# A change to a kernel

A Trainium2 kernel in raw Bass. Each change is traced through the code before it is run; then its result is given, and at the end why.

## The inputs

The reference program's inputs, by name, type and shape:

~~~text
r_user_rep: float32 [512, 512]
r_indices: int32 [512, 50]
L0_rec_item_embeddings: float32 [12500, 512]
L0_rec_W_fuse: float32 [1024, 512]
L0_rec_b_fuse: float32 [512]
L0_rec_W_proj: float32 [512, 12500]
L0_rec_b_proj: float32 [12500]
~~~

## The kernel

This version passes the check below. Parts that the changes do not touch are left out, as marked.

~~~python
from contextlib import ExitStack
import concourse.bass as bass
from concourse import mybir
P = 128
F32 = mybir.dt.float32
F32R = mybir.dt.float32r
BF16 = mybir.dt.bfloat16
I32 = mybir.dt.int32
ALU = mybir.AluOpType
ACT = mybir.ActivationFunctionType
AX_X = mybir.AxisListType.X
TILES = 4
HK = 4
CHUNK = 500
RESIDENT = 7
ROUNDS = 9
UNITS = 7
SLOTS = (11, 11, 17, 17)
LISTING = 2
LISTED = 7
SORTED = 24
RING = 9
USES = tuple(n + (t < LISTING) for t, n in enumerate(SLOTS))
START = tuple(sum(USES[:t]) for t in range(TILES))
HOME_AT = (2, 2, 2, 2)
LAPS_AT = (9, 8, 7, 7)
DVE_FIRST = 7
PE_FIRST = SLOTS[0] - DVE_FIRST
# ... lines 29 to 39 stand in the diff
    K = indices.shape[1] // TILES
    V = table.shape[0]
    CHUNKS = V // CHUNK
    LAST = V - 1
    COLUMNS = SORTED + K
    assert B == TILES * P and H == HK * P and V % CHUNK == 0 and CHUNKS == RESIDENT + 2 * ROUNDS
    assert max(SLOTS) + 2 < SORTED < K and AHEAD + 2 * (RESIDENT - 1) == SLOTS[-1] and SLOTS[0] + 2 + LISTED <= SORTED
# ... lines 47 to 49 left out
    out_dram = out.rearrange("(t p) v -> t p v", p=P)
    out_pairs = out.rearrange("(q s p) v -> s p q v", q=2, s=2, p=P)
    with ExitStack() as ctx:
        def sb(name, shape, dt=F32):
            return ctx.enter_context(nc.sbuf_tensor(name, shape, dt))
        def sem(name):
            return ctx.enter_context(nc.semaphore(name))
        w_hi = sb("w_hi", [P, 2 * UNITS, 2, CHUNK], F32R)
        w_lo = sb("w_lo", [P, 2 * UNITS, 2, CHUNK], F32R)
        w_raw = sb("w_raw", [P, 2, HK, CHUNK])
# ... lines 60 to 65 left out
        raws = [w_raw[:, 0, :, :], w_raw[:, 1, :, :]] + [
            early[:, a, :, :].rearrange("p k n -> p (k n)")[:, 0:HK * CHUNK].rearrange("p (k n) -> p k n", n=CHUNK)
            for a in range(2)]
        out_sb = sb("out_sb", [P, OUT_SLOTS, CHUNK])
        key_left = sb("key_left", [P, 2, K])
        key_sorted = sb("key_sorted", [P, SORTED])
        mask = sb("mask", [P, TILES, SORTED])
# ... lines 73 to 78 left out
        laps_i = sb("laps_i", [1, TILES], I32)
        n_left = sb("n_left", [P, TILES])
        too_many = sb("too_many", [P, LISTING])
        offset = sb("offset", [P, LISTING])
# ... lines 83 to 88 stand in the diff
            def fb(name, shape, dt=F32):
                return first.enter_context(nc.sbuf_tensor(name, shape, dt))
            w0_hi = fb("w0_hi", [P, HK, CHUNK], F32R)
            w0_lo = fb("w0_lo", [P, HK, CHUNK], F32R)
            ring = fb("ring", [P, RING, H])
            home = fb("home", [P, H])
            total = fb("total", [P, H])
            last_rows = fb("last_rows", [P, H])
            wf_ret = fb("wf_ret", [P, HK, H])
            ret_t = fb("ret_t", [P, HK, P])
        with ExitStack() as lists:
            def lb(name, shape):
                return lists.enter_context(nc.sbuf_tensor(name, shape, BF16))
            spots = lb("spots", [P, LISTING, LISTED, P])
# ... lines 103 to 105 left out
            listing = lb("listing", [P, LISTING, LISTED, 4])
            spot = lb("spot", [P, LISTING, LISTED + 1])
            counts_b = lb("counts_b", [P, TILES])
            extras = lb("extras", [P, LISTING])
            ones = lb("ones", [P, 2])
        part_out = sb("part_out", [P, 2, 2, CHUNK])
        odd_sum = sb("odd_sum", [P, 2, CHUNK])
        first_bias = sb("first_bias", [P, 2, CHUNK])
# ... lines 114 to 117 left out
        t_sums = sb("t_sums", [P, 2, 2, CHUNK])
        kept_sums = [f_sum[:, :, 0:CHUNK], odd_sum[:, :, :]]
        pair_bias = [[t[:, j, 0:CHUNK] for j in range(2)] for t in (
            first_bias, s_sum[:, :, :].rearrange("p (a b) n -> p a (b n)", a=2))]
        pair_out = [part_out[:, 0, :, :], part_out[:, 1, :, :], out_sb[:, 0:2, :]]
        pairs_ps = [ctx.enter_context(nc.psum_tensor(f"pair{i}", [P, 2, 512], F32)) for i in range(4)]
        banks = [pairs_ps[i // 2][:, i % 2, :] for i in range(8)]
        idx = out_sb[:, 0, 0:TILES * K].bitcast(I32)
        key = out_sb[:, 0, TILES * K:2 * TILES * K]
        flags = out_sb[:, 1, 0:TILES * K]
        bias_rows = total[:, 0:CHUNK]
        bias_split = f_lo[:, TILES - 1, :, :].rearrange("p k n -> p (k n)")[:, 0:CHUNK]
        bias_pick = f_hi[:, TILES - 1, 0, 0:RESIDENT]
        kept = [ret_t[:, k, :] for k in range(HK)] + [out_sb[:, 2, j * P:(j + 1) * P] for j in range(2)]
        places = out_sb[:, 2, 2 * P:3 * P]
        places_i = ring[:, RING - 1, 0:P].bitcast(I32)
        fused_ps = banks[0:HK]
        total_ps = banks[4]
        wide_ps = banks[5:8]
        first_ps = wide_ps[2]
        offset_ps = wide_ps[0][:, 0:2 * LISTING]
# ... lines 139 to 144 stand in the diff
        wf_user_landed = [sem(f"wf_user_landed{k}") for k in range(HK)]
        wf_ret_landed = sem("wf_ret_landed")
        last_landed = sem("last_landed")
        bf_landed = sem("bf_landed")
        bias_rows_landed = sem("bias_rows_landed")
        bias_hi_ready = sem("bias_hi_ready")
        bias_lo_ready = sem("bias_lo_ready")
        w_landed = [[sem(f"w_landed{e}_{h}") for h in range(2)] for e in range(4)]
        bias_landed = [sem(f"bias_landed{c}") for c in range(RESIDENT)]
        out_stored = [sem(f"out_stored{s}") for s in range(OUT_SLOTS)]
        slot_landed = [sem(f"slot_landed{p}") for p in range(RING)]
# ... lines 156 to 161 left out
        packed = sem("packed")
# ... lines 163 to 169 left out
        dve_step = sem("dve_step")
# ... lines 171 to 175 left out
        n_left_ready = sem("n_left_ready")
        mask_ready = sem("mask_ready")
        kept_ready = sem("kept_ready")
        added = sem("added")
        home_added = sem("home_added")
        last_added = sem("last_added")
        slot_summed = sem("slot_summed")
        late_summed = sem("late_summed")
        user_fused = sem("user_fused")
        ret_turned = sem("ret_turned")
# ... lines 186 to 192 left out
        copied = sem("copied")
        seeded = sem("seeded")
# ... lines 195 to 214 left out
        pair_stored = [sem(f"pair_stored{s}") for s in range(OUT_SLOTS)]
        def raw_of(c):
            return c % 4
        def raw_uses(c):
            return c // 4 + 1
        def chunk_unit(of, c, k):
            if c == 0:
                return (w0_hi, w0_lo)[of][:, k:k + 2, :]
            return (w_hi, w_lo)[of][:, 2 * (c - 1) + k // 2, :, :]
        def chunk_rows(of, c, k):
            if c == 0:
                return (w0_hi, w0_lo)[of][:, k, :]
            return (w_hi, w_lo)[of][:, 2 * (c - 1) + k // 2, k % 2, :]
# ... lines 228 to 232 left out
            return raws[pair_raw(i, j)][:, 2 * k:2 * k + 2, :]
        def unit_place(i, u):
            return (2 * (RESIDENT - 1) + UNITS * (i % 2) + u) % (2 * UNITS)
        def unit(of, i, u):
# ... lines 237 to 242 stand in the diff
        def units_made(i, u):
            return UNITS * i + u + 1
        def pair_loads(i):
            return i // 2 + 1
        def static(t):
            return SLOTS[t] + 1
        def place(t, i):
            return (START[t] + i) % RING
        def slot_uses(t, i):
            return (START[t] + i) // RING + 1
        def last_add(t):
            return SLOTS[t] - 1 - PE_LAST if t == 1 else SLOTS[t] - 1
# ... lines 255 to 274 stand in the diff
                      .then_inc(w_landed[raw_of(c)][h], 16)
            def load_bias(c):
                sp.dma_start(bias[:, BIAS_AT[c]:BIAS_AT[c] + 1, 0:CHUNK],
                             bp_dram[:, c * CHUNK:(c + 1) * CHUNK].unsqueeze(1).to_broadcast([P, 1, CHUNK]))\
                  .then_inc(bias_landed[c], 16)
            def store(t, c):
                g = group_of(t, c)
                wait_copied(sp, g)
                sp.dma_start(out_dram[t, :, c * CHUNK:(c + 1) * CHUNK], out_sb[:, g % OUT_SLOTS, :])\
                  .then_inc(out_stored[g % OUT_SLOTS], 16)
            sp.dma_start(idx[:, 0:K], indices[:, 0:K]).then_inc(first_idx_landed, 16)
            for k in range(HK):
                sp.dma_start(wf_user[:, k, :], wf_dram[0, :, k, :]).then_inc(wf_user_landed[k], 16)
# ... lines 288 to 293 stand in the diff
                sp.dma_start(bias_rows[row:row + RESIDENT, :],
# ... lines 295 to 311 stand in the diff
                    load_bias(c)
            def load_block(i, k, j):
                sp.dma_start(b_block(i, k, j), w_proj[pair_chunk(i, j), :, 2 * k:2 * k + 2, :])\
# ... lines 315 to 319 left out
            def load_pair_bias(i):
                for j in range(2):
                    c = pair_chunk(i, j)
                    sp.dma_start(pair_bias[i % 2][j].unsqueeze(1),
                                 bp_dram[:, c * CHUNK:(c + 1) * CHUNK].unsqueeze(1).to_broadcast([P, 1, CHUNK]))\
                      .then_inc(pair_bias_landed[i % 2][j], 16)
            def store_pair(i, n):
# ... lines 327 to 329 left out
                sp.wait_ge(pair_evacuated, e + 1)
                sp.dma_start(out_pairs[half, :, :, c * CHUNK:(c + 1) * CHUNK], pair_out[e % OUT_SLOTS])\
                  .then_inc(pair_stored[e % OUT_SLOTS], 16)
# ... lines 333 to 338 left out
            sp.wait_ge(seeded, 2 * RESIDENT + 2)
            load_block(1, 0, 0)
            for c in range(RESIDENT):
                if c == 1:
                    sp.wait_ge(projected, group_of(TILES - 1, 0) + 1)
                    load_pair_bias(0)
                store(3, c)
                if c == 1:
                    sp.wait_ge(seeded, 2 * RESIDENT + 5)
# ... lines 348 to 350 left out
                if c == 4:
                    sp.wait_ge(seeded, 3 * RESIDENT)
                    load_block(1, 1, 1)
            sp.wait_ge(s_lo_ready, 2)
            load_pair_bias(1)
            for i in range(ROUNDS):
                if i + 2 < ROUNDS:
                    sp.wait_ge(unit_lo, units_made(i, B22))
# ... lines 359 to 367 left out
            for q in range(2):
                sp.wait_ge(last_evacuated, q + 1)
                c = CHUNKS - 1
                sp.dma_start(out_dram[2 * q, :, c * CHUNK:(c + 1) * CHUNK], pair_out[(4 * ROUNDS - 1) % OUT_SLOTS][:, q, :])\
                  .then_inc(last_stored, 16)
            for s in range(OUT_SLOTS):
                sp.wait_ge(out_stored[s], 16 * len(range(s, TILES * RESIDENT, OUT_SLOTS)))
                sp.wait_ge(pair_stored[s], 16 * len(range(s, 4 * ROUNDS - 1, OUT_SLOTS)))
            sp.wait_ge(last_stored, 32)
        @block.gpsimd
        def _(pool):
            nc.gpsimd.memset(ident[:], 0.0).then_inc(zeroed, 1)
            nc.gpsimd.memset(rows[:, :, COLUMNS:COLUMNS + 1], 0).then_inc(padded, 1)
            nc.gpsimd.memset(total[:], 0.0).then_inc(total_zeroed, 1)
# ... lines 382 to 384 left out
            nc.gpsimd.affine_select(out=ident[:], in_=ident[:], compare_op=ALU.not_equal, fill=1.0, base=0,
# ... lines 386 to 390 left out
            def place_free(t, i):
                q = START[t] + i - RING
                if q < 0:
# ... lines 394 to 402 stand in the diff
                else:
                    pool.wait_ge(added, adds_done(u, j))
            def gather_home(t):
                if t:
                    pool.wait_ge(home_added, t)
                gather(home[:], rows[:, t, 0:1]).then_inc(home_landed[t], 16)
            def more_laps(t):
# ... lines 410 to 412 left out
                laps = pool.value_load(laps_i[0:1, t:t + 1], min_val=2, max_val=COLUMNS - SLOTS[t])
                with pool.Fori(1, laps) as lap:
# ... lines 415 to 417 left out
                    gather(home[:], lap_row[:, t:t + 1], compute_op=ALU.add).then_inc(home_landed[t], 16)
            for t in range(TILES):
                for i in range(USES[t]):
                    if t == 0 and (i == 0 or (i + 1) % 8 == 0):
                        pool.wait_ge(rows_ready, (i + 1) // 8 + 1)
                    elif i == 0:
# ... lines 424 to 428 left out
                    if i == SLOTS[t]:
# ... lines 430 to 432 left out
                    gather(ring[:, place(t, i), :], list_row[:, t:t + 1] if i == SLOTS[t] else rows[:, t, i + 1:i + 2],
                           **skip).then_inc(slot_landed[place(t, i)], 16)
        @block.scalar
        def _(act):
            for k in range(HK):
                act.dma_start(user_t[:, k, :], user_dram[k]).then_inc(user_landed[k], 16)
            def split_hi(c, halves=(0, 1)):
                for h in halves:
                    act.wait_ge(w_landed[raw_of(c)][h], 16 * raw_uses(c))
                    nc.scalar.copy(chunk_unit(0, c, 2 * h), raws[raw_of(c)][:, 2 * h:2 * h + 2, :])\
                      .then_inc(hi_ready, 1)
            def keep(i):
                nc.scalar.activation(kept[i], ident[:], ACT.Copy, scale=mask[:, 0, DVE_FIRST + i + 1:DVE_FIRST + i + 2])\
                  .then_inc(kept_ready, 1)
            def mean(t):
                act.wait_ge(ret_turned, t + 1)
# ... lines 449 to 451 left out
                    nc.scalar.mul(ret_t[:, k, :], turn_bank(t)[:, k * P:(k + 1) * P], 1.0 / K).then_inc(ret_ready, 1)
            def share_last(t):
                act.wait_ge(n_left_ready, 1)
# ... lines 455 to 461 stand in the diff
                for n in parts:
                    act.wait_ge(fused, HK * t + n + 1)
                    nc.scalar.activation(f_hi[:, t, n, :], fused_ps[n][:, t * P:(t + 1) * P], ACT.Identity,
                                         bias=bf_col[:, n:n + 1]).then_inc(f_hi_ready, 1)
            def keep_last(j):
                act.wait_ge(mask_ready, 2)
                act.wait_ge(fused, HK)
                nc.scalar.activation(ret_t[:, j, :], ident[:], ACT.Copy,
                                     scale=mask[:, 1, last_add(1) + j + 2:last_add(1) + j + 3]).then_inc(kept_ready, 1)
            def copy_out(t, c):
                g = group_of(t, c)
                act.wait_ge(projected, g + 1)
                if g >= OUT_SLOTS:
# ... lines 475 to 489 stand in the diff
            act.wait_ge(ident_ready, 1)
            nc.scalar.copy(ident_b[:], ident[:]).then_inc(ident_b_ready, 1)
            act.wait_ge(mask_ready, 1)
            for i in range(PE_FIRST):
                keep(i)
            nc.scalar.copy(bias_pick, ident[:, 0:RESIDENT]).then_inc(bias_hi_ready, 1)
# ... lines 496 to 537 stand in the diff
            copy_out(1, RESIDENT - 1)
            fused_hi(2, (0, 1))
            seed(2, 1)
            fused_hi(2, (2, 3))
            seed(2, 2)
            for c in range(RESIDENT - 3):
                copy_out(2, c)
                seed(2, c + 3)
            copy_out(2, RESIDENT - 3)
# ... lines 547 to 550 left out
            def unit_hi_of(i, u):
                if u in (B11, B21):
                    act.wait_ge(pair_landed[pair_raw(i, 0)][u == B21], 16 * pair_loads(i))
                elif u == B22:
# ... lines 555 to 557 left out
                if i < 2:
                    if unit_place(i, u) < 2 * (RESIDENT - 1):
                        act.wait_ge(projected, group_of(TILES - 1, 1 + unit_place(i, u) // 2) + 1)
                elif u in (B21,):
                    act.wait_ge(c_done, i - 1)
                elif u in (T1, B22):
# ... lines 564 to 567 left out
            def keep_sum(i, n):
# ... lines 569 to 571 left out
                elif n == 2:
                    act.wait_ge(pair_evacuated, 4 * i + 1)
                elif n == 0 and i:
                    act.wait_ge(pair_evacuated, 4 * (i - 1) + 2)
                nc.scalar.copy(kept_sums[n % 2], a_ps[i % 2][:, :, 0:CHUNK]).then_inc(sum_kept, 1)
            def seed_b(i):
# ... lines 578 to 582 left out
                nc.scalar.copy(b_ps[:, :, 0:CHUNK], pair_bias[i % 2][1].unsqueeze(1).to_broadcast([P, 2, CHUNK]))\
                  .then_inc(b_seeded, 1)
            def seed_c(i):
# ... lines 586 to 590 left out
                nc.scalar.copy(c_ps[:, :, 0:CHUNK], pair_bias[i % 2][0].unsqueeze(1).to_broadcast([P, 2, CHUNK]))\
                  .then_inc(c_seeded, 1)
            unit_hi_of(0, B11)
            copy_out(2, RESIDENT - 2)
            seed(3, 0)
            mean(3)
            copy_out(2, RESIDENT - 1)
            fused_hi(3, (0, 1))
            seed(3, 1)
            fused_hi(3, (2, 3))
            seed(3, 2)
            s_hi_of(0)
            copy_out(3, 0)
            seed(3, 3)
            s_hi_of(1)
            copy_out(3, 1)
            seed(3, 4)
            unit_hi_of(0, T2)
            unit_hi_of(0, B21)
            copy_out(3, 2)
# ... lines 611 to 650 left out
        def _(dve):
# ... lines 652 to 656 left out
            def keys(a, b):
                here, raw = key[:, a:b], idx[:, a:b]
# ... lines 659 to 661 left out
            def number():
# ... lines 663 to 669 left out
                for t in range(LISTING):
                    m = nc.vector.tensor_copy(listing[:, t, :, 2], token[:].to_broadcast([P, LISTED]))
                then(m)
            def key_of(t):
                return key[:, t * K:(t + 1) * K] if t < LISTING else rows[:, t, SORTED:COLUMNS].bitcast(F32)
            def sort(t):
                src = key_of(t)
                for n in range(SORTED // 8):
                    top = key_sorted[:, 8 * n:8 * n + 8]
                    then(nc.vector.max(top, src))
                    if t == 0:
                        nc.vector.tensor_scalar(rows[:, t, 8 * n:8 * n + 8], top, -1.0, None, ALU.mult)\
# ... lines 682 to 685 left out
                if t:
                    nc.vector.tensor_scalar(rows[:, t, 0:SORTED], key_sorted[:], -1.0, None, ALU.mult)\
                      .then_inc(rows_ready, 1)
                nc.vector.tensor_scalar(mask[:, t, :], key_sorted[:], -float(LAST), None, ALU.is_gt)\
                  .then_inc(mask_ready, 1)
                nc.vector.tensor_scalar(lap_row[:, t:t + 1], key_sorted[:, static(t):static(t) + 1], -1.0, None, ALU.mult)\
                  .then_inc(lap_row_set[t], 1)
                if t < LISTING:
                    later_keys = key_sorted[:, static(t) + 1:static(t) + 1 + LISTED]
                    then(nc.vector.tensor_scalar(listing[:, t, :, 0], later_keys, -1.0, -float(LAST), ALU.mult, ALU.add))
                    then(nc.vector.scalar_tensor_tensor(listing[:, t, :, 1], later_keys, float(LAST),
                                                        listing[:, t, :, 0], ALU.add, ALU.add))
                nc.vector.tensor_scalar(rows[:, t, SORTED:COLUMNS], src, -1.0, None, ALU.mult)\
# ... lines 699 to 702 left out
            def count():
                then(nc.vector.tensor_scalar(flags, key[:], -float(LAST), None, ALU.is_gt))
                then(nc.vector.tensor_reduce(n_inner[:], flags.rearrange("p (t k) -> p t k", k=K), AX_X, ALU.add))
                nc.vector.tensor_copy(counts_b[:], n_inner[:]).then_inc(counted, 1)
                nc.vector.tensor_scalar(extras[:], n_inner[:, 0:LISTING], -float(static(0) + 1), 0.0, ALU.add, ALU.max)\
                  .then_inc(counted, 1)
                then(nc.vector.tensor_copy(rows[:, LISTING:TILES, SORTED:COLUMNS].bitcast(F32),
                                           key[:, LISTING * K:TILES * K].rearrange("p (t k) -> p t k", k=K)))
            def count_columns():
                first, rest = most[:, 0:LISTING], most[:, LISTING:TILES]
# ... lines 713 to 715 left out
                nc.vector.tensor_scalar(over[:, 0, LISTING:TILES], rest, base + 0.5, float(SORTED - base),
                                        ALU.is_gt, ALU.mult)
                then(nc.vector.tensor_scalar(over[:, 0, 0:LISTING], first, static(0) + 1 + LISTED + 0.5, None, ALU.is_gt))
                nc.vector.tensor_scalar(over[:, 1, LISTING:TILES], rest, SORTED + 0.5, float(K), ALU.is_gt, ALU.mult)
                then(nc.vector.scalar_tensor_tensor(too_many[:], offset_ps[:, LISTING:2 * LISTING], P + 0.5,
                                                    over[:, 0, 0:LISTING], ALU.is_gt, ALU.max))
                nc.vector.scalar_tensor_tensor(offset[:], too_many[:], FAR, offset_ps[:, 0:LISTING], ALU.mult, ALU.add)
                nc.vector.tensor_scalar(first, too_many[:], float(COLUMNS - static(0) - 1), float(static(0) + 1),
                                        ALU.mult, ALU.add)
                then(nc.vector.scalar_tensor_tensor(rest, over[:, 0, LISTING:TILES], float(base),
                                                    over[:, 1, LISTING:TILES], ALU.add, ALU.add))
                nc.vector.tensor_scalar(laps_i[:, 0:LISTING], most[0:1, 0:LISTING], float(SLOTS[0]), None, ALU.subtract)\
                  .then_inc(laps_ready, 1)
                nc.vector.tensor_scalar(laps_i[:, LISTING:TILES], most[0:1, LISTING:TILES], float(SLOTS[-1]), None,
                                        ALU.subtract).then_inc(laps_ready, 1)
            def count_left():
                then(nc.vector.tensor_tensor(taken[:, 1, :], n_inner[:], most[:], ALU.min))
                then(nc.vector.tensor_scalar(taken[:, 0, :], n_inner[:], 1.0, None, ALU.max))
                for a, b in ((0, LISTING), (LISTING, TILES)):
                    m = nc.vector.scalar_tensor_tensor(taken[:, 1, a:b], taken[:, 1, a:b], float(static(a)),
                                                       taken[:, 0, a:b], ALU.max, ALU.subtract)
# ... lines 737 to 744 stand in the diff
                nc.vector.tensor_tensor(spots[:, t, :, :], places_b[:].unsqueeze(1).to_broadcast([P, LISTED, P]),
                                        spot[:, t, 0:LISTED].unsqueeze(2).to_broadcast([P, LISTED, P]), ALU.is_equal)\
                  .then_inc(spots_ready, 1)
            def list_rows(t):
                dve.wait_ge(packed, t + 1)
                then(nc.vector.tensor_copy(list_sum[:, t, :], list_ps[:, t, :]))
                nc.vector.scalar_tensor_tensor(list_row[:, t:t + 1], list_sum[:, t, 0:1], float(LAST), list_sum[:, t, 1:2],
                                               ALU.add, ALU.subtract).then_inc(listed, 1)
            def list_taken(t):
                if t:
                    dve.wait_ge(fused, HK)
                nc.vector.tensor_scalar(ret_t[:, PE_LAST, :] if t else kept[PE_FIRST], places, list_sum[:, t, 2:3],
                                        None, ALU.is_equal).then_inc(list_kept, 1)
# ... lines 758 to 766 stand in the diff
                    dve.wait_ge(home_added, t + 1)
                else:
                    dve.wait_ge(added, adds_done(t, i - 1))
                if i == last_add(t):
# ... lines 771 to 788 stand in the diff
                      .then_inc(lap_row_set[t], 1)
                dve.wait_ge(home_landed[t], laps * 16)
                nc.vector.tensor_tensor(total_ps[:] if t else total[:], total_ps[:], home[:], ALU.add).then_inc(home_added, 1)
            def split_lo(c, halves=(0, 1)):
                for h in halves:
                    dve.wait_ge(hi_ready, 2 * c + h + 1)
                    raw, hi, lo = raws[raw_of(c)], chunk_unit(0, c, 2 * h), chunk_unit(1, c, 2 * h)
                    for k in range(2):
                        m = nc.vector.tensor_tensor(lo[:, k, :], raw[:, 2 * h + k, :], hi[:, k, :].bitcast(F32),
                                                    ALU.subtract)
                    m.then_inc(lo_ready, 1)
            def bias_lo():
                dve.wait_ge(bias_hi_ready, 3)
                nc.vector.tensor_tensor(bias_split[LO_ROW:LO_ROW + RESIDENT, :], bias_rows[LO_ROW:LO_ROW + RESIDENT, :],
                                        bias_split[LO_ROW:LO_ROW + RESIDENT, :].bitcast(F32), ALU.subtract)\
                  .then_inc(bias_lo_ready, 1)
            def fused_lo(t, parts=range(HK)):
                for n in parts:
                    dve.wait_ge(f_hi_ready, HK * t + n + 1)
                    nc.vector.scalar_tensor_tensor(f_lo[:, t, n, :], fused_ps[n][:, t * P:(t + 1) * P],
                                                   bf_col[:, n:n + 1], f_hi[:, t, n, :].bitcast(F32),
                                                   ALU.add, ALU.subtract).then_inc(f_ready, 1)
            def add_pair(t, i):
                add(t, i)
                add(t, i + 1)
            def f_of(a, k):
                return f_sum[:, a, 2 * k * P:2 * (k + 1) * P]
            def f_total(q):
                dve.wait_ge(f_ready, HK * (2 * q + 2))
                if q == 0:
                    dve.wait_ge(ret_turned, TILES)
                nc.vector.tensor_tensor(f_sum[:, :, :].rearrange("p a n -> p (a n)"),
                                        f_hi[:, 2 * q:2 * q + 2, :, :].rearrange("p t k n -> p (t k n)").bitcast(F32),
                                        f_lo[:, 2 * q:2 * q + 2, :, :].rearrange("p t k n -> p (t k n)").bitcast(F32),
                                        ALU.add).then_inc(f_summed, 1)
            def s_start(q):
# ... lines 825 to 827 left out
                nc.vector.tensor_tensor(s_sum[:, 0, :], f_of(1, 0), f_of(1, 1), ALU.add).then_inc(s_step, 1)
# ... lines 829 to 841 left out
            def t_sum(i, n):
                here, there = [t_sums[:, x, :, :] for x in range(2)]
                if n == 1:
# ... lines 845 to 848 left out
                    m = nc.vector.tensor_tensor(here, b_block(i, 0, 1), b_block(i, 0, 0), ALU.subtract)
                elif n == 2:
# ... lines 851 to 854 left out
                    m = nc.vector.tensor_tensor(there, b_block(i, 1, 1), here, ALU.subtract)
                elif n == 3:
# ... lines 857 to 866 left out
            def evacuate_pair(i, n):
# ... lines 868 to 872 left out
                elif n == 1:
# ... lines 874 to 876 left out
                elif n == 2:
                    dve.wait_ge(a_done, 4 * i + 4)
                    ps, with_it = a_ps[i % 2], pair_bias[i % 2][0].unsqueeze(1).to_broadcast([P, 2, CHUNK])
# ... lines 880 to 882 left out
                if e >= OUT_SLOTS:
                    dve.wait_ge(pair_stored[e % OUT_SLOTS], 16 * (e // OUT_SLOTS))
                elif e == 2:
                    for s in range(2):
# ... lines 887 to 892 stand in the diff
            sort(0)
            dve.wait_ge(idx_landed, 16)
            keys(K, TILES * K)
            count()
            sort(1)
# ... lines 898 to 923 stand in the diff
            add(1, 2)
            add(1, 3)
            split_lo(3)
            add(1, 4)
            add(1, 5)
            split_lo(4)
            add(1, 6)
            add(1, 7)
# ... lines 932 to 947 stand in the diff
                        add(t + 1, AHEAD + 2 * c)
                        add(t + 1, AHEAD + 2 * c + 1)
                        if AHEAD + 2 * c + 1 == HOME_AFTER[t + 1]:
# ... lines 951 to 953 left out
                    elif t == 1:
# ... lines 955 to 957 left out
                if t == 1:
                    fused_lo(2)
                    add_pair(3, 2)
                    add(3, 4)
# ... lines 962 to 1016 left out
            dve.wait_ge(pair_stored[e % OUT_SLOTS], 16 * (e // OUT_SLOTS))
            for q in range(2):
                dve.wait_ge(last_done, q + 1)
                nc.vector.tensor_tensor(pair_out[e % OUT_SLOTS][:, q, :], b_ps[:, q, 0:CHUNK], kept_sums[1][:, q, :],
                                        ALU.add).then_inc(last_evacuated, 1)
        @block.tensor
        def _(pe):
# ... lines 1024 to 1029 left out
                return m
            def sum_in(rows_in, taken, first=False, last=False, ps=first_ps):
                for k in range(HK):
                    m = nc.tensor.matmul(ps[:, k * P:(k + 1) * P], rows_in[:, k * P:(k + 1) * P], taken,
# ... lines 1034 to 1040 stand in the diff
                        pe.wait_ge(kept_ready, PE_FIRST + j + 1)
                    else:
                        pe.wait_ge(list_kept, 2)
                    pe.wait_ge(slot_landed[place(1, i)], 16 * slot_uses(1, i))
                    sum_in(ring[:, place(1, i), :], ret_t[:, j, :], first=(j == 0), ps=turn_bank(1)).then_inc(late_summed, 1)
            def turn_sum(t):
                if t == 1:
                    turn_slots()
# ... lines 1049 to 1055 stand in the diff
                m.then_inc(ret_turned, 1)
            def fuse(t):
                if t == 0:
                    pe.wait_ge(wf_ret_landed, 16)
                for n in range(HK):
                    for k in range(HK):
                        if n == 0:
                            pe.wait_ge(ret_ready, HK * t + k + 1)
                        m = nc.tensor.matmul(fused_ps[n][:, t * P:(t + 1) * P], wf_ret[:, k, n * P:(n + 1) * P],
                                             ret_t[:, k, :], start=False, stop=(k == HK - 1), skip_group_check=True)
                    m.then_inc(fused, 1)
            def project(t, c, ps, first=False, halfway=None, on_bias=False):
                for k in range(HK):
# ... lines 1069 to 1072 left out
                    if first:
                        pe.wait_ge(f_ready, HK * t + k + 1)
                    hi, lo = chunk_rows(0, c, k), chunk_rows(1, c, k)
                    for f, w in ((f_hi, hi), (f_hi, lo), (f_lo, hi)):
                        m = nc.tensor.matmul(ps[:, 0:CHUNK], f[:, t, k, :], w, start=False,
                                             stop=(f is f_lo and k == HK - 1), skip_group_check=on_bias)
                m.then_inc(projected, 1)
# ... lines 1080 to 1086 stand in the diff
                    pe.wait_ge(bias_lo_ready, 1)
                    pe.wait_ge(listed, LISTING)
                if t == 0:
                    nc.tensor.matmul(group_bank(t, c)[:, 0:CHUNK],
                                     bias_pick[:, c:c + 1].to_broadcast([P, P]),
                                     bias_split, start=True, stop=False)
                project(t, c, group_bank(t, c), first=(c == 0), halfway=halfway, on_bias=(t > 0))
            def sum_slot(i):
                if i < SLOTS[0]:
                    pe.wait_ge(kept_ready, i - DVE_FIRST + 1)
# ... lines 1097 to 1109 stand in the diff
            pe.wait_ge(counted, 2)
            for t in range(TILES):
                nc.tensor.matmul(first_ps[:, t * P:(t + 1) * P], counts_b[:, t:t + 1].to_broadcast([P, P]), ident_b[:],
                                 start=True, stop=True)
            pe.wait_ge(places_ready, 2)
            nc.tensor.matmul(offset_ps[:, 0:LISTING], later[:], extras[:], start=True, stop=True)
            nc.tensor.matmul(offset_ps[:, LISTING:2 * LISTING], ones[:, 0:1].to_broadcast([P, P]), extras[:],
# ... lines 1117 to 1134 stand in the diff
                    if halfway is not None:
                        fuse(halfway)
            def block_product(i, u, ps, rows_of, start=False, stop=False, pairs=range(2)):
                pe.wait_ge(unit_lo, units_made(i, u))
                for q in pairs:
                    for k in range(2):
                        f, f_rest = rows_of(q, k)
                        hi, lo = unit(0, i, u)[:, k, :], unit(1, i, u)[:, k, :]
                        nc.tensor.matmul(ps[:, q, 0:CHUNK], f, hi, start=start and k == 0, stop=False,
                                         skip_group_check=True)
                        nc.tensor.matmul(ps[:, q, 0:CHUNK], f, lo, start=False, stop=False, skip_group_check=True)
                        m = nc.tensor.matmul(ps[:, q, 0:CHUNK], f_rest, hi, start=False, stop=stop and k == 1,
# ... lines 1147 to 1152 left out
            wait_copied(pe, group_of(TILES - 1, RESIDENT - 4))
            for i in range(ROUNDS):
# ... lines 1155 to 1157 left out
                elif i >= 2:
# ... lines 1159 to 1163 left out
                else:
                    project_resident(TILES - 1, RESIDENT - 1)
# ... lines 1166 to 1179 left out
def kernel(**inputs):
# ... lines 1181 to 1187 left out
    laid = {
# ... lines 1189 to 1194 left out
        "w_proj": w_proj.reshape(HK, P, -1, CHUNK).transpose(2, 1, 0, 3),
# ... lines 1196 to 1206 left out
~~~

## The check

Each version is built for the chip and then run in the instruction-level simulator with its race detector on. The run must end, and the outputs must be finite and agree with the reference within bounds. A version can fail by a data race, a semaphore race, a deadlock, NaN or inf, wrong values, a read of memory that it has not written, or a refusal by the build. The simulator fills memory that was never written with NaN and refuses most reads of bytes that still belong to an earlier tile. The race detector takes semaphore waits and drains, with what follows from them, as order. Queue order serves between TensorE's matmuls and transposes, except in the row-tile case below; on another engine it does not order a compute instruction's write after an earlier compute instruction's read, whatever the distance. It also counts as data races, when nothing orders them, two engines on one PSUM bank and 32-partition quadrant, reads included; two matmuls from different row tiles of one tiling mode into one bank and quadrant; and two Pool instructions in which different Q7 cores both read or both write the same 16 partitions, the cores being counted from each operand's start partition. A wait on an engine's compute instruction covers its earlier compute instructions. Most reads of SBUF or PSUM bytes last written under another tensor's name are refused, padding included.

## Change 1, to the kernel above

~~~diff
--- before.py
+++ after.py
@@ -29,11 +29,12 @@
 PE_LAST = 0
 AHEAD = 5
 TURN_EVERY = RESIDENT + 1
-HOME_AFTER = (0, 7, 6, 6)
+HOME_AFTER = (6, 7, 6, 6)
 FAR = 1024.0
 OUT_SLOTS = 3
 BIAS_AT = (4, 5, 6, 7, 0, 2, 3)
 LO_ROW = 32
+WARM = 16
 GATE = 9
 def retrieval_scores(nc, user_t_in, indices, table, w_fuse, b_fuse, last_item, w_proj, b_proj, out):
     H, B = user_t_in.shape
@@ -83,6 +84,7 @@
         list_row = sb("list_row", [P, LISTING], I32)
         list_sum = sb("list_sum", [P, LISTING, 3])
         token = sb("token", [P, 1])
+        warm = w_hi[:, 2 * UNITS - 1, :, :].rearrange("p k n -> p (k n)")
         bf_col = sb("bf_col", [P, HK])
         ident = sb("ident", [P, P])
         with ExitStack() as first:
@@ -139,6 +141,7 @@
         list_ps = wide_ps[1][:, 0:3 * LISTING].rearrange("p (t a) -> p t a", a=3)
         b_ps, c_ps = pairs_ps[0], pairs_ps[1]
         a_ps = pairs_ps[2:4]
+        warm_ready = sem("warm_ready")
         first_idx_landed = sem("first_idx_landed")
         idx_landed = sem("idx_landed")
         user_landed = [sem(f"user_landed{k}") for k in range(HK)]
@@ -237,6 +240,7 @@
             return (w_hi, w_lo)[of][:, unit_place(i, u), :, :]
         B11, T2, B21, T3, T1, T4, B22 = range(UNITS)
         LAST_GROUP = TILES * RESIDENT - 1
+        LATE = RESIDENT - 1
         def unit_source(i, u):
             return {B11: b_block(i, 0, 0), B21: b_block(i, 1, 0), B22: b_block(i, 1, 1), T3: b_block(i, 0, 1),
                     T1: t_sums[:, 0, :, :], T2: t_sums[:, 1, :, :], T4: t_sums[:, 1, :, :]}[u]
@@ -255,20 +259,30 @@
         def adds_done(t, i):
             return (DVE_FIRST if t else 0) + sum(last_add(u) + 1 for u in range(1, t)) + i + 1
         def turn_bank(t):
+            if t == 1:
+                return wide_ps[LATE % 3]
             return wide_ps[(TURN_EVERY * t - 1) % 3] if t else first_ps
         def group_bank(t, c):
             if group_of(t, c) == LAST_GROUP:
                 return wide_ps[1]
+            if t < 2 and c == LATE:
+                return wide_ps[(TURN_EVERY + LATE - 1 + t) % 3]
+            if t == 1:
+                return wide_ps[(LATE + 1 + c) % 3]
             return wide_ps[(TURN_EVERY * t + c) % 3]
         def group_of(t, c):
+            if t < 2 and c == LATE:
+                return 2 * LATE + t
+            if t == 1:
+                return LATE + c
             return RESIDENT * t + c
         def wait_copied(engine, g):
             engine.wait_ge(copied, g + 1)
         block = ctx.enter_context(nc.Block())
         @block.sync
         def _(sp):
-            def load_chunk(c):
-                for h in range(2):
+            def load_chunk(c, halves=(0, 1)):
+                for h in halves:
                     if c >= 4:
                         sp.wait_ge(lo_ready, 2 * (c - 4) + h + 1)
                     sp.dma_start(raws[raw_of(c)][:, 2 * h:2 * h + 2, :], w_proj[c, :, 2 * h:2 * h + 2, :])\
@@ -288,6 +302,7 @@
                 if k == 0:
                     sp.dma_start(idx[:, K:TILES * K], indices[:, K:TILES * K]).then_inc(idx_landed, 16)
             sp.dma_start(last_rows[:], last_item.to_broadcast([P, H])).then_inc(last_landed, 16)
+            sp.wait_ge(slot_landed[place(0, 0)], 16)
             load_chunk(0)
             sp.wait_ge(total_zeroed, 1)
             for row in (0, LO_ROW):
@@ -295,17 +310,19 @@
                              b_proj[0:RESIDENT * CHUNK].rearrange("(c n) -> c n", n=CHUNK))\
                   .then_inc(bias_rows_landed, 16)
             sp.dma_start(bf_col[:], b_fuse).then_inc(bf_landed, 16)
-            load_chunk(1)
+            load_chunk(1, (0,))
             sp.dma_start(wf_ret[:], wf_dram[1]).then_inc(wf_ret_landed, 16)
+            load_chunk(1, (1,))
             sp.wait_ge(user_fused, 1)
             sp.wait_ge(slot_landed[place(0, GATE)], 16 * slot_uses(0, GATE))
-            for c in range(2, RESIDENT):
+            for c in range(2, LATE):
                 load_chunk(c)
-            sp.wait_ge(w_landed[raw_of(RESIDENT - 1)][1], 16 * raw_uses(RESIDENT - 1))
+            sp.wait_ge(slot_landed[place(1, 7)], 16 * slot_uses(1, 7))
             for c in range(RESIDENT):
                 if BIAS_AT[c] >= HK:
                     sp.wait_ge(lo_ready, 2 * 4)
                     load_bias(c)
+            load_chunk(LATE)
             for c in range(RESIDENT):
                 if BIAS_AT[c] < HK:
                     sp.wait_ge(lo_ready, 2 * RESIDENT)
@@ -394,9 +411,7 @@
                     return
                 u = max(u for u in range(TILES) if START[u] <= q)
                 j = q - START[u]
-                if u == 0 and j == SLOTS[0]:
-                    pool.wait_ge(ret_turned, 1)
-                elif u == 0 and j >= DVE_FIRST:
+                if u == 0 and j >= DVE_FIRST:
                     pool.wait_ge(slot_summed, j - DVE_FIRST + 1)
                 elif j > last_add(u):
                     pool.wait_ge(late_summed, j - last_add(u))
@@ -455,7 +470,7 @@
                 act.wait_ge(last_landed, 16)
                 if t == 1:
                     act.wait_ge(home_added, 1)
-                else:
+                elif t > 1:
                     act.wait_ge(added, adds_done(t - 1, last_add(t - 1)))
                 nc.scalar.activation(total_ps[:], last_rows[:], ACT.Copy, scale=n_left[:, t:t + 1]).then_inc(last_added, 1)
             def fused_hi(t, parts=range(HK)):
@@ -475,15 +490,22 @@
                     act.wait_ge(out_stored[g % OUT_SLOTS], 16 * (g // OUT_SLOTS))
                 nc.scalar.copy(out_sb[:, g % OUT_SLOTS, :], group_bank(t, c)[:, 0:CHUNK]).then_inc(copied, 1)
             def store_first(c):
-                act.wait_ge(copied, c + 1)
-                act.dma_start(out_dram[0, :, c * CHUNK:(c + 1) * CHUNK], out_sb[:, c % OUT_SLOTS, :])\
-                  .then_inc(out_stored[c % OUT_SLOTS], 16)
+                g = group_of(0, c)
+                act.wait_ge(copied, g + 1)
+                act.dma_start(out_dram[0, :, c * CHUNK:(c + 1) * CHUNK], out_sb[:, g % OUT_SLOTS, :])\
+                  .then_inc(out_stored[g % OUT_SLOTS], 16)
             def seed(t, c):
                 act.wait_ge(bias_landed[c], 16)
                 if c == 2:
                     act.wait_ge(ret_ready, HK * (t + 1))
                 elif group_of(t, c) == LAST_GROUP:
                     act.wait_ge(copied, LAST_GROUP - 1)
+                elif t == 1 and c < LATE:
+                    act.wait_ge(copied, group_of(1, c - 3) + 1 if c > 2 else group_of(0, LATE - 2 + c) + 1)
+                elif t == 1:
+                    act.wait_ge(copied, group_of(1, LATE - 2) + 1)
+                elif t == 2 and c == 0:
+                    act.wait_ge(copied, group_of(0, LATE) + 1)
                 else:
                     act.wait_ge(copied, group_of(t, c - 3) + 1 if c > 2 else group_of(t - 1, RESIDENT - 2 + c) + 1)
                 nc.scalar.copy(group_bank(t, c)[:, 0:CHUNK], bias[:, BIAS_AT[c], 0:CHUNK]).then_inc(seeded, 1)
@@ -496,42 +518,46 @@
             act.wait_ge(bias_hi_ready, 1)
             nc.scalar.copy(bias_pick[LO_ROW:LO_ROW + RESIDENT, :],
                            ident[LO_ROW:LO_ROW + RESIDENT, LO_ROW:LO_ROW + RESIDENT]).then_inc(bias_hi_ready, 1)
+            share_last(0)
             act.wait_ge(bias_rows_landed, 32)
             nc.scalar.copy(bias_split, bias_rows).then_inc(bias_hi_ready, 1)
             act.wait_ge(packed, LISTING)
             split_hi(0)
-            split_hi(1)
+            split_hi(1, (0,))
             share_last(1)
             mean(0)
-            split_hi(2, (0,))
+            split_hi(1, (1,))
             act.wait_ge(bf_landed, 16)
             fused_hi(0)
-            split_hi(2, (1,))
+            split_hi(2)
             split_hi(3)
-            for c in range(RESIDENT):
-                if c == RESIDENT - 1:
+            for c in range(LATE):
+                if c == LATE - 1:
                     share_last(2)
                     mean(1)
                 copy_out(0, c)
-                if c < PE_LAST:
-                    keep_last(c)
                 store_first(c)
                 if c == 2:
                     split_hi(5)
                 elif c in (0, 1):
                     split_hi(4, (c,))
-                elif c in (3, 4):
-                    split_hi(6, (c - 3,))
             seed(1, 0)
             fused_hi(1, (0, 1))
             seed(1, 1)
             fused_hi(1, (2, 3))
             seed(1, 2)
-            for c in range(RESIDENT - 3):
+            split_hi(LATE, (0,))
+            for c in range(LATE - 3):
                 copy_out(1, c)
                 seed(1, c + 3)
-            copy_out(1, RESIDENT - 3)
-            copy_out(1, RESIDENT - 2)
+                if c == 0:
+                    split_hi(LATE, (1,))
+            copy_out(1, LATE - 3)
+            copy_out(1, LATE - 2)
+            seed(1, LATE)
+            copy_out(1, LATE - 1)
+            copy_out(0, LATE)
+            store_first(LATE)
             seed(2, 0)
             share_last(3)
             mean(2)
@@ -737,8 +763,6 @@
                 then(m)
                 nc.vector.scalar_tensor_tensor(n_left[:], taken[:, 1, :], float(K), most[:], ALU.add, ALU.subtract)\
                   .then_inc(n_left_ready, 1)
-                dve.wait_ge(n_left_ready, 1)
-                dve.wait_ge(last_landed, 16)
             def list_spots(t):
                 then(nc.vector.scalar_tensor_tensor(spot[:, t, 0:LISTED], places[:, 0:LISTED], offset[:, t:t + 1],
                                                     mask[:, t, static(t) + 1:static(t) + 1 + LISTED], ALU.add, ALU.mult))
@@ -758,9 +782,6 @@
             def add(t, i):
                 here = ring[:, place(t, i), :]
                 dve.wait_ge(slot_landed[place(t, i)], 16 * slot_uses(t, i))
-                if t == 0 and i == 0:
-                    nc.vector.tensor_scalar(total_ps[:], here, mask[:, 0, 1:2], None, ALU.mult).then_inc(added, 1)
-                    return
                 if i == 0:
                     dve.wait_ge(last_added, t + 1)
                 elif t and i == HOME_AFTER[t] + 1:
@@ -771,18 +792,13 @@
                     dve.wait_ge(ret_turned, t)
                 nc.vector.scalar_tensor_tensor(total[:] if i == last_add(t) else total_ps[:], here,
                                                mask[:, t, i + 1:i + 2], total_ps[:], ALU.mult, ALU.add).then_inc(added, 1)
-            def add_last():
-                dve.wait_ge(added, adds_done(0, DVE_FIRST - 1))
-                nc.vector.scalar_tensor_tensor(total_ps[:], last_rows[:], n_left[:, 0:1], total_ps[:], ALU.mult, ALU.add)\
-                  .then_inc(last_added, 1)
             def add_home(t):
                 if t == 0:
                     dve.wait_ge(padded, 1)
                 laps = dve.value_load(laps_i[0:1, t:t + 1], min_val=2, max_val=COLUMNS - SLOTS[t])
+                dve.wait_ge(added, adds_done(t, HOME_AFTER[t]))
                 if t == 0:
-                    dve.wait_ge(last_added, 1)
-                else:
-                    dve.wait_ge(added, adds_done(t, HOME_AFTER[t]))
+                    dve.wait_ge(bias_lo_ready, 1)
                 with dve.Fori(1, laps) as lap:
                     dve.wait_ge(home_landed[t], lap * 16 + 16)
                     nc.vector.tensor_copy(lap_row[:, t:t + 1], rows[:, t, bass.ds(lap + static(t), 1)])\
@@ -887,6 +903,7 @@
                         dve.wait_ge(out_stored[s], 16 * len(range(s, TILES * RESIDENT, OUT_SLOTS)))
                 nc.vector.tensor_tensor(pair_out[e % OUT_SLOTS], ps[:, :, 0:CHUNK], with_it, ALU.add)\
                   .then_inc(pair_evacuated, 1)
+            nc.vector.memset(warm[:, 0:2 * P].bitcast(F32), 1.0).then_inc(warm_ready, 1)
             number()
             dve.wait_ge(first_idx_landed, 16)
             keys(0, K)
@@ -898,26 +915,25 @@
             sort(2)
             count_columns()
             list_spots(0)
+            count_left()
+            list_spots(1)
             for i in range(4):
                 add(0, i)
             list_rows(0)
             list_taken(0)
-            list_spots(1)
             for i in range(4, DVE_FIRST):
                 add(0, i)
-            count_left()
-            add_last()
             bias_lo()
-            dve.wait_ge(bias_lo_ready, 1)
             dve.wait_ge(laps_ready, 2)
             add_home(0)
             split_lo(0)
             list_rows(1)
-            split_lo(1)
             fused_lo(0, (0,))
+            split_lo(1, (0,))
             fused_lo(0, (1,))
             add(1, 0)
             fused_lo(0, (2, 3))
+            split_lo(1, (1,))
             add(1, 1)
             list_taken(1)
             split_lo(2)
@@ -932,16 +948,16 @@
             split_lo(5, (0,))
             add_home(1)
             split_lo(5, (1,))
-            split_lo(6, (0,))
             for i in range(8, last_add(1) + 1):
                 add(1, i)
-            split_lo(6, (1,))
             add_pair(2, 0)
             add(2, 2)
             fused_lo(1, (0, 1))
             add(2, 3)
             fused_lo(1, (2, 3))
+            split_lo(LATE, (0,))
             add(2, 4)
+            split_lo(LATE, (1,))
             for t in (1, 2):
                 for c in range(RESIDENT):
                     if c < RESIDENT - 1:
@@ -1034,7 +1050,7 @@
                                          start=(first and k == 0), stop=last, skip_group_check=True)
                 return m
             def turn_slots():
-                wait_copied(pe, group_of(0, RESIDENT - 3))
+                wait_copied(pe, group_of(0, LATE - 3))
                 for j in range(PE_LAST + 1):
                     i = last_add(1) + 1 + j
                     if j < PE_LAST:
@@ -1049,7 +1065,7 @@
                     pe.wait_ge(added, adds_done(1, last_add(1)))
                     sum_in(total[:], ident[:], last=True, ps=turn_bank(1)).then_inc(ret_turned, 1)
                     return
-                wait_copied(pe, group_of(t - 1, RESIDENT - 3))
+                wait_copied(pe, group_of(t - 1, LATE - 1 if t == 2 else RESIDENT - 3))
                 pe.wait_ge(added, adds_done(t, last_add(t)))
                 for k in range(HK):
                     m = nc.tensor.transpose(turn_bank(t)[:, k * P:(k + 1) * P], total[:, k * P:(k + 1) * P], ident[:])
@@ -1080,7 +1096,7 @@
             def project_resident(t, c, halfway=None):
                 g = group_of(t, c)
                 if t:
-                    pe.wait_ge(seeded, g - RESIDENT + 1)
+                    pe.wait_ge(seeded, RESIDENT * (t - 1) + c + 1)
                 elif g >= 3:
                     wait_copied(pe, g - 3)
                 if g == 0:
@@ -1097,13 +1113,16 @@
                 else:
                     pe.wait_ge(list_kept, 1)
                 pe.wait_ge(slot_landed[place(0, i)], 16 * slot_uses(0, i))
-                return sum_in(ring[:, place(0, i), :], kept[i - DVE_FIRST], first=(i == DVE_FIRST), last=(i == SLOTS[0]))
+                return sum_in(ring[:, place(0, i), :], kept[i - DVE_FIRST], first=(i == DVE_FIRST))
             def pack_list(t):
                 pe.wait_ge(spots_ready, t + 1)
                 for j in range(LISTED):
                     m = nc.tensor.matmul(list_ps[:, t, :], spots[:, t, j, :], listing[:, t, j, 0:3],
                                          start=(j == 0), stop=(j == LISTED - 1), skip_group_check=True)
                 m.then_inc(packed, 1)
+            pe.wait_ge(warm_ready, 1)
+            for x in range(WARM):
+                nc.tensor.matmul(total_ps[:, 0:2 * P], warm[:, 0:P], warm[:, 0:2 * P], start=True, stop=True)
             user_part(0)
             pe.wait_ge(ident_ready, 1)
             pe.wait_ge(ident_b_ready, 1)
@@ -1117,18 +1136,24 @@
                              start=True, stop=True).then_inc(counts_moved, 1)
             user_part(1)
             user_part(2)
-            pack_list(0)
             user_part(3).then_inc(user_fused, 1)
-            pack_list(1)
+            for t in range(LISTING):
+                pack_list(t)
             pe.wait_ge(laps_ready, 2)
             for i in range(DVE_FIRST, USES[0]):
-                if i == SLOTS[0]:
-                    pe.wait_ge(home_added, 1)
-                    sum_in(total[:], ident[:])
-                m = sum_slot(i)
-                m.then_inc(slot_summed if i < SLOTS[0] else ret_turned, 1)
+                sum_slot(i).then_inc(slot_summed, 1)
+            pe.wait_ge(home_added, 1)
+            sum_in(total[:], ident[:], last=True).then_inc(ret_turned, 1)
             fuse(0)
-            for t in range(TILES):
+            for c in range(LATE):
+                project_resident(0, c, 1 if c == LATE - 1 else None)
+            fuse(1)
+            for c in range(LATE):
+                project_resident(1, c)
+            project_resident(0, LATE)
+            project_resident(1, LATE, 2)
+            fuse(2)
+            for t in range(2, TILES):
                 for c in range(RESIDENT - (t == TILES - 1)):
                     halfway = t + 1 if c == RESIDENT - 1 else None
                     project_resident(t, c, halfway)
~~~

### Trace

1. Hunks in order.
- `HOME_AFTER[0]` 0 to 6; `WARM = 16`.
- `warm`: a view of `w_hi[:, 13]`, F32R; semaphore `warm_ready`; `LATE = 6`.
- `turn_bank`, `group_bank`, `group_of`: new numbering over `wide_ps` (banks 5 to 7).
- SP: `load_chunk` by halves; new waits on `slot_landed`; chunk 6 loaded after four biases.
- Pool `place_free`: the `ret_turned` branch removed.
- ACT: `share_last(0)` added, `store_first` by group, new waits in `seed`, programme reordered.
- DVE: `add_last`, the first-add special case and two waits of `count_left` removed; `add_home` waits; memset of `warm`; splits reordered.
- PE: waits in `turn_slots`, `turn_sum`, `project_resident`; 16 matmuls into `total_ps` (bank 4); tile 0 sum and projection order.

2. `warm`. The writer is `nc.vector.memset(warm[:, 0:2 * P].bitcast(F32), 1.0)`, under the name `w_hi`, and PE waits `warm_ready` 1 before reading columns 0:256 of 1000. Both matmul operands are F32R in SBUF, the output is 256 fp32 columns of one bank. Elsewhere F32R tiles are written as F32R and bitcast only on reads. Does the build refuse an F32R matmul operand last written as F32? The Trainium skill does not say; the point stays open. The next writer of place 13 is `unit_hi_of(0, T2)` (`unit_place(0, 1)` = 13), on ACT after `copy_out(3, 1)` waits `projected`, which covers the earlier matmuls.

3. Bank 4 after the warm matmuls. The next access is `share_last(0)` on ACT, behind `n_left_ready` 1. That increment follows `count_columns()` on DVE, which reads `offset_ps`, written by PE after the warm matmuls. The wait is in left-out lines 713 to 715; `counts_moved` is incremented on that matmul. The activation overwrites all 512 columns, and no matmul accumulates through `total_ps` among the printed lines.

4. `count_left` lost `dve.wait_ge(n_left_ready, 1)` and `last_landed`. Both served `add_last`; ACT's `share_last` has both. `add(0, 0)` now waits `last_added` 1, given by `share_last(0)`. Is there a cycle? ACT reaches it after `mask_ready` 1 and `bias_hi_ready` 1, and `count_left()` now stands before `add(0, 0)`. None closes. `last_added` still counts 1, 2, 3, 4 for t = 0..3.

5. `add_home(0)`. It waits `added` = `adds_done(0, 6)` = 7. Is `add(0, 6)` the last add writing `total`? `last_add(0)` = 10, so all seven write `total_ps`. The write of `total[:]` must follow the read of `bias_rows` by `bias_lo()`: `dve.wait_ge(bias_lo_ready, 1)` closes it, and `bias_hi_ready` 3 covers ACT's copy. `share_last(1)` waits `home_added` 1 before rewriting bank 4.

6. Ring. `USES` = (12, 12, 17, 17), `START` = (0, 12, 24, 41). For q = 11, `slot_summed` must reach 11 − 7 + 1 = 5; PE now increments it for i = 7..11, five times. The waiter is gather 20, tile 1 slot 8. SP's wait: `place(1, 7)` = 19 % 9 = 1, uses 3, value 48. Gather 19 needs `slot_summed` 4 only. Could the count pass 48 unordered? The next use is gather 28, needing `add(1, 7)`; `add(1, 8)` onward and `add_home(1)` come later on DVE, and the old programme had the same kind of wait at `GATE`. Gather 28 is issued after `added` for tile 1 slot 7, with no order to SP's wait, but value 48 is met only by gather 19's completion, since gather 28 is ordered behind it through `add(1, 7)`.

7. Group numbers and banks (index in `wide_ps`). Tile 0, c = 0..5: g 0..5, banks 0,1,2,0,1,2. `turn_bank(1)` = 0. Tile 1, c = 0..5: g 6..11, banks 1,2,0,1,2,0. (0,6): g 12, bank 13 % 3 = 1. (1,6): g 13, bank 2. `turn_bank(2)` = 15 % 3 = 0. (2,0): g 14, bank 1. PE projects in the order 0..13, and ACT copies in that order, so `projected` and `copied` count alike.

8. Bank reuse.
- `turn_slots` waits `copied` 4: g 3, the last user of bank 0.
- `seed(1, 0)` waits g 4 (bank 1), `seed(1, 1)` g 5 (bank 2), `seed(1, 2)` `ret_ready` 8 (mean(1) left bank 0).
- `seed(1, 3..5)` wait g 6, 7, 8: banks 1, 2, 0.
- `project_resident(0, 6)` waits `wait_copied(pe, 9)`: g 9 is (1,3), bank 1.
- `seed(1, 6)` writes bank 2 and waits `group_of(1, 4) + 1` = 11: g 10, bank 2.
- `turn_sum(2)` waits g 11, bank 0.
- `seed(2, 0)` waits g 12, bank 1; `seed(2, 1)` waits `group_of(1, 6) + 1` = 14, bank 2.
Each wait names the previous reader of its bank. `seeded`: (1,c) waits c + 1, and `seed(1, 6)` is the seventh.

9. Stores. Tile 0 goes out from ACT; the lines that call `store(1, c)` and `store(2, c)` on SP are left out (333 to 338). `store` uses `group_of`, so an order c = 0..6 waits g 6..11, then 13. `copy_out` of g 13 needs the store of g 10, of g 14 that of g 11, of g 15 that of g 12 (ACT), all issued earlier. Slot counts per `g % 3` are unchanged.

10. `hi_ready` and `lo_ready`. ACT order: chunk 0, (1,0), (1,1), 2, 3, (4,0), (4,1), 5, (6,0), (6,1): counts 1..14 in order. DVE's printed splits keep the same order. PE's waits on `lo_ready` lie in left-out lines 1069 to 1072.

11. Cycles on ACT. `mean(0)` precedes `split_hi(1, (1,))`; it needs `ret_turned` 1, from `home_added` 1, before any split on DVE. `fused_lo(0, (0,))` needs `fused_hi(0)`, behind `split_hi(1, (1,))`, which waits on a DMA only. `mean(1)` at c = 5 precedes `copy_out(0, 5)`; `turn_sum(1)` runs halfway through (0,5), needing `copied` 4, `list_kept` 2 and `add(1, 10)`, which needs `last_added` 2 and `split_hi(5)` at c = 2. `share_last(2)` needs the same add. `split_hi(6)` needs chunk 6: SP waits `lo_ready` 8, then 5 and 6, all early. `split_lo(LATE, (1,))` needs `copy_out(1, 0)`, needing `fused_lo(1)`, earlier on DVE. `seed(1, 2)` and `seed(1, 3)` need biases 2 and 3, in the first group. Biases 4 to 6 wait `lo_ready` 14, given by `split_lo(LATE, (1,))`; `seed(1, 4)` comes after `split_hi(LATE, (1,))`. No cycle.

12. `list_ps` (bank 6) is read by `list_rows(0)` after `packed` 1, while `pack_list(1)` now follows at once. Does anything order them? `pack_list(1)` waits `spots_ready` 2. Before the change DVE ran `list_rows(0)` (its copy fenced by `then`) before `list_spots(1)`, so that wait covered the read. Now `list_spots(1)` stands before `add(0, 0..3)` and `list_rows(0)`. DVE reads `list_ps[:, 0, :]` after `packed` 1 only; PE writes `list_ps[:, 1, :]` after `spots_ready` 2 only. Does an add bring order? They wait `slot_landed`, `last_added` 1 and `added`; `share_last(0)` precedes `act.wait_ge(packed, LISTING)` on ACT, so none carries `packed` 2. The Trainium skill, PSUM — Partial Sum Buffer, states that two engines collide in one bank and quadrant even at different columns.

13. Weighing. Banks, counts and cycles close in steps 4 to 11. Step 12 leaves PE's writes and DVE's read of bank 6, all 128 partitions, unordered on every schedule. The F32R writer of step 2 would come first if refused, but that rests on unknown builder behaviour. The forecast is a data race on bank 6.

Verdict before the run: it fails with a data race (chance of passing: 10 in 100).

### Result

The version failed with a data race.

~~~text
PsumBankConflict: PSUM bank conflict (core 0): DVE READ(pair3) and the earlier PE WRITE(pair3) both use PSUM bank 6, partitions 0-31, and nothing orders them: the earlier instruction is PE instruction #52 and engine DVE is only synchronized with PE instructions through #45.
Prior Instruction I-2233 :  PE Matmult out=[dt.float32@pair3_set+3:[[1024, 128], [1, 3]]] in=[dt.bfloat16@listing_set+52:[[56, 128], [1, 3]], dt.bfloat16@spots_set+1664:[[1792, 128], [1, 128]]] start_tensor_calc=False stop_tensor_calc=True tile_size=(128, 128) tile_position=(0, 0)  update:S[packed]++1
Current Instruction I-1395 : DVE TensorCopy wait:S[packed]>=1 out=[dt.float32@list_sum_set:[[6, 128], [1, 3]]] in=[dt.float32@pair3_set:[[1024, 128], [1, 3]]]  update:S[dve_step]++1
~~~

## Trying a fix

Step 12 found this fault: DVE's TensorCopy in `list_rows(0)`, waiting `packed` 1, reads `pair3` in bank 6, while PE instruction #52, the last matmul of `pack_list(1)`, writes it and DVE is synchronized only through #45. The read must wait for both packs; this keeps the new order.

~~~diff
--- before.py
+++ after.py
@@ -771,5 +771,5 @@
                   .then_inc(spots_ready, 1)
             def list_rows(t):
-                dve.wait_ge(packed, t + 1)
+                dve.wait_ge(packed, LISTING)
                 then(nc.vector.tensor_copy(list_sum[:, t, :], list_ps[:, t, :]))
                 nc.vector.scalar_tensor_tensor(list_row[:, t:t + 1], list_sum[:, t, 0:1], float(LAST), list_sum[:, t, 1:2],
~~~

With `packed` 2 awaited, every matmul of both `pack_list` calls precedes DVE's first copy from bank 6. No cycle arises: `list_spots(1)` already stands before `list_rows(0)` on DVE, and PE needs nothing later from DVE to pack. No count changes. The remaining risk is a second fault hidden behind the first, in the reordered banks, stores or chunk loads, partly in left-out lines; the printed waits close, so passing is likelier. Chance of passing: 80 in 100.

The patched version passed the check.

The run confirms that waiting for both increments of `packed` removes the report, and that no other fault showed behind it; the patched version was not run on a chip. The patch cures the fault with a real order. It gives up the overlap of DVE's copy for tile 0 with `pack_list(1)` on PE, and keeps every part of the change. The reordered hunks passed only together, so none is proven alone.

## Why change 1 failed

Two engines must not use one PSUM bank and quadrant at once, even at disjoint columns: the rule comes from the check and the Trainium skill, PSUM — Partial Sum Buffer. Before the change, `list_rows(0)` came before `list_spots(1)` on DVE, so PE's wait for `spots_ready` 2 covered the read. A chip would be harmed too if the accesses overlapped (not run): that page reports a collision error and mostly wrong data for the reader.

The trace in hindsight. Step 12 decided it.

Step 6 holds: gather 28, which raises the count to 64, is ordered behind gather 19 through `add(1, 7)`. An increment that a wait did not count is safe when it is ordered after the increments that the wait counted, so SP's wait for 48 needs no order with gather 28. The patched version keeps that wait and passed.

Step 2's doubt is settled for the build: the F32 memset of `warm` was accepted; the chip case is not run.

Steps 3, 9 and 10 rested partly on left-out lines. The patched version keeps these places, and the bank numbering of steps 7 and 8, unchanged.

To carry over. When a producer step is moved earlier in an engine's programme, list the PSUM reads that used to precede its increment and check which matmuls into the same bank that increment releases. A wait that covers only the reader's own columns does not order it against writes to other columns of the bank.
